# A change to a kernel

A Trainium2 kernel in Tile for eight cores. Each change is traced through the code before it is run; then its result is given, and at the end why.

## The inputs

From the reference program:

~~~python
kernel_name = 'mk_cond_seq_d2_seqx_r2_c563f6'
~~~

The reference program's inputs, by name, type and shape, before any split over the cores:

~~~text
x: bfloat16 [8, 512, 512]
cond_2048: bfloat16 [8, 1024]
mask_BxSx1_fk1: bfloat16 [8, 512, 1]
mask_BxS_ff1: bfloat16 [8, 512]
L0_cond_ln_w: bfloat16 [512]
L0_cond_ln_b: bfloat16 [512]
L0_cond_Wq: bfloat16 [512, 512]
L0_cond_bq: bfloat16 [512]
L0_cond_Wk: bfloat16 [512, 512]
L0_cond_bk: bfloat16 [512]
L0_cond_Wv: bfloat16 [512, 512]
L0_cond_bv: bfloat16 [512]
L0_cond_W_emb: bfloat16 [1024, 1024]
L0_cond_b_emb: bfloat16 [1024]
L0_cond_ln2_w: bfloat16 [512]
L0_cond_ln2_b: bfloat16 [512]
L0_cond_W_out: bfloat16 [512, 512]
L0_cond_b_out: bfloat16 [512]
L1_cond_norm_w: bfloat16 [512]
L1_cond_norm_b: bfloat16 [512]
L1_cond_q_w: bfloat16 [512, 512]
L1_cond_q_b: bfloat16 [512]
L1_cond_k_w: bfloat16 [512, 512]
L1_cond_k_b: bfloat16 [512]
L1_cond_v_w: bfloat16 [512, 512]
L1_cond_v_b: bfloat16 [512]
L1_cond_emb_w: bfloat16 [1024, 1024]
L1_cond_emb_b: bfloat16 [1024]
L1_cond_sb_norm_w: bfloat16 [512]
L1_cond_sb_norm_b: bfloat16 [512]
L1_cond_out_w: bfloat16 [512, 512]
L1_cond_out_b: bfloat16 [512]
~~~

## The kernel

This version passes the check below. Parts that the changes do not touch are left out, as marked.

~~~python
from concourse import bass, mybir
from concourse.libnrt import PhysicalAddress, get_dma_mask_from_physical, logical_to_physical_core_id
BF = mybir.dt.bfloat16
F32 = mybir.dt.float32
ALU = mybir.AluOpType
ACTF = mybir.ActivationFunctionType
AX = mybir.AxisListType
P = 128
T = 512
D = 512
NT = 4
EPS = 1e-5
# ... lines 13 to 21 left out
SAFE_SCORE2 = 3600.0
def kernel(tc, ins, outs):
    nc = tc.nc
    out = outs[0]
    V, S, G, PE = nc.vector, nc.scalar, nc.gpsimd, nc.tensor
    branch_engines = [mybir.EngineType.PE, mybir.EngineType.DVE, mybir.EngineType.Activation]
    import contextlib
    with contextlib.ExitStack() as ctx:
        cst = ctx.enter_context(tc.sbuf_pool(name="cst", bufs=1))
        wp = ctx.enter_context(tc.sbuf_pool(name="wp", bufs=1))
        act = ctx.enter_context(tc.sbuf_pool(name="act", bufs=1))
        rot = ctx.enter_context(tc.sbuf_pool(name="rot", bufs=2))
        fbk = ctx.enter_context(tc.sbuf_pool(name="fbk", bufs=1))
        psA = ctx.enter_context(tc.psum_pool(name="psA", bufs=2))
        psB = ctx.enter_context(tc.psum_pool(name="psB", bufs=4))
        def bank(dt=F32):
            if dt == F32:
                return psB.tile([P, 512], F32, name="bk", tag="bk")
            return psB.tile([P, 1024], BF, name="bkh", tag="bk")
        x_sb = act.tile([P, NT, D], BF, name="x_sb")
# ... lines 42 to 58 left out
        rowsA = cst.tile([16, P], BF, name="rowsA")
        rowsB = cst.tile([64, P], BF, name="rowsB")
        NA = load_rows(rowsA, ["L0_cond_ln_w", "L0_cond_ln_b", "mask_BxSx1_fk1", "L0_cond_bq"], nc.scalar, 0)
        def load_w(name, eng, pieces=2):
            w = wp.tile([P, 4, D], BF, name="w_" + name)
            src = ins[name].rearrange("(c p) d -> p c d", p=P)
# ... lines 65 to 73 left out
        m0bc = load_bc(ins["mask_BxSx1_fk1"].rearrange("o s q -> o (s q)"), "m0bc", nc.sync)
        wv0 = load_w("L0_cond_Wv", nc.sync, 1)
        bv0 = load_bc(ins["L0_cond_bv"].rearrange("(o d) -> o d", o=1), "bv0", nc.sync)
        wq0 = load_w("L0_cond_Wq", nc.sync, 1)
        bo0 = load_bc(ins["L0_cond_b_out"].rearrange("(o d) -> o d", o=1), "bo0", nc.sync)
        m1bc = load_bc(ins["mask_BxS_ff1"][:, :], "m1bc", nc.sync)
        bv1 = load_bc(ins["L1_cond_v_b"].rearrange("(o d) -> o d", o=1), "bv1", nc.sync)
        NB = load_rows(rowsB, ["mask_BxS_ff1", "cond_2048", "L0_cond_ln2_w", "L0_cond_ln2_b", "L0_cond_b_emb",
                               "L1_cond_norm_w", "L1_cond_norm_b", "L1_cond_q_b", "L1_cond_k_b",
                               "L1_cond_sb_norm_w", "L1_cond_sb_norm_b", "L1_cond_emb_b"], nc.sync, NA)
        def load_emb(name, eng):
            w = wp.tile([P, 8, 2 * D], BF, name="we_" + name, tag="we")
            src = ins[name].rearrange("(c p) d -> p c d", p=P)
            for i in range(4):
                eng.dma_start(out=w[:, 2 * i:2 * i + 2, :], in_=src[:, 2 * i:2 * i + 2, :])
            return w
        we0 = load_emb("L0_cond_W_emb", nc.sync)
        wo0 = load_w("L0_cond_W_out", nc.sync, 1)
        bq0r = cst.tile([1, D], BF, name="bq0r")
# ... lines 93 to 96 left out
        bo1 = load_bc(ins["L1_cond_out_b"].rearrange("(o d) -> o d", o=1), "bo1", nc.sync)
        we1 = load_emb("L1_cond_emb_w", nc.sync)
        wo1 = load_w("L1_cond_out_w", nc.sync, 1)
        region1 = tc.manual_schedule(engines={mybir.EngineType.PE, mybir.EngineType.Activation, mybir.EngineType.DVE,
                                              mybir.EngineType.Pool})
        ctx1 = contextlib.ExitStack()
        ctx1.enter_context(region1)
        warm = cst.tile([P, D], BF, name="warm")
        V.memset(warm[:], 0.0)
        mhalf = cst.tile([P, NT], F32, name="mhalf")
        V.memset(mhalf[:], -0.5)
        ones1 = cst.tile([1, P], BF, name="ones1")
# ... lines 109 to 114 stand in the diff
        G.memset(ident[:], 1.0)
        G.affine_select(out=ident[:], in_=ident[:], compare_op=ALU.is_equal, fill=0.0, base=0,
                        pattern=[[-1, P]], channel_multiplier=1)
        pair = cst.tile([P, 2], BF, name="pair")
# ... lines 119 to 137 stand in the diff
        def columns(rows, n, col):
            colp = bank(BF)
            PE.transpose(colp[:, :n], rows[:n, :], ident[:n, :n])
            S.activation(out=col[:], in_=colp[:, :n], func=ACTF.Copy)
        def cvs(name):
            a, r = where[name]
            return colA[:, a:a + r] if a < NA else colB[:, a - NA:a - NA + r]
# ... lines 145 to 164 stand in the diff
                    f(n_)
        def turned(z, tiles):
            wd = P * len(tiles)
            tps = []
            for c2 in range(2):
                tp = bank(BF)
                for ci in range(2):
                    c = 2 * c2 + ci
                    for i, t in enumerate(tiles):
                        PE.transpose(tp[:, ci * wd + i * P: ci * wd + (i + 1) * P], z[:, t, c * P:(c + 1) * P], ident[:])
                tps.append(tp)
            return tps
        def transposed(z, w, b, dst, tiles, only_act=False):
            wd = P * len(tiles)
            n0 = tiles[0] * P
            tps = turned(z, tiles)
            for c in (0, 2, 1, 3):
                src = tps[c // 2][:, (c % 2) * wd:(c % 2 + 1) * wd]
                d = dst[:, c, n0:n0 + wd]
                if c < 2 and not only_act:
                    V.tensor_scalar(out=d, in0=src, scalar1=w(c), scalar2=b(c), op0=ALU.mult, op1=ALU.add)
                else:
                    S.activation(out=d, in_=src, func=ACTF.Identity, scale=w(c), bias=b(c))
        def mask_weight(mbc, name, tag):
            mm = cst.tile([P, 1], F32, name="mm" + tag)
            V.tensor_reduce(out=mm[:], in_=mbc[:], axis=AX.X, op=ALU.max)
            em = cst.tile([P, NT], F32, name="em" + tag)
            V.tensor_scalar(out=em[:], in0=cvs(name), scalar1=mm[:], scalar2=1e6, op0=ALU.subtract, op1=ALU.mult)
            emb = cst.tile([P, NT], BF, name="embb" + tag)
            S.activation(out=emb[:], in_=em[:], func=ACTF.Exp)
            emv = cst.tile([P, NT], F32, name="emv" + tag)
            V.tensor_tensor(out=emv[:], in0=emb[:], in1=cvs(name), op=ALU.mult)
            return mm, emb, emv
        def value_bias(bv, emv, tag):
            bvm = act.tile([P, NT, D], BF, name="bvm" + tag, tag="bvm" + tag)
            for t in range(NT):
                G.tensor_tensor(out=bvm[:, t, :], in0=bv[:], in1=emv[:, t:t + 1].to_broadcast([P, D]), op=ALU.mult)
            return bvm
        def all_true(good, n, total, tag):
            rows = good.shape[0]
            fp = bank()
            PE.matmul(fp[0:1, :n], lhsT=onesc[:rows, :], rhs=good, start=True, stop=True)
            cnt = cst.tile([1, 1], F32, name="cnt" + tag)
            V.tensor_reduce(out=cnt[:], in_=fp[0:1, :n], axis=AX.X, op=ALU.add)
            flag = cst.tile([1, 1], mybir.dt.int32, name="flag" + tag)
            V.tensor_scalar(out=flag[:], in0=cnt[:], scalar1=total - 0.5, scalar2=None, op0=ALU.is_lt)
            return flag
        def unsafe(flag, label, engines=branch_engines):
            return tc.If(nc.values_load(flag[0:1, 0:1], engines=engines, min_val=0, max_val=1), label=label)
        def with_bias(src, bo, tag):
            xb = act.tile([P, NT, D], F32, name="xb" + tag, tag="xb")
            for t in range(NT):
                G.tensor_tensor(out=xb[:, t, :], in0=src[:, t, :], in1=bo[:], op=ALU.add)
            return xb
        z0 = act.tile([P, NT, D], BF, name="z0", tag="z")
        xnT = act.tile([P, 4, T], BF, name="xnT", tag="xnT")
        ek = act.tile([P, NT, D], BF, name="ek", tag="e1")
        vv = act.tile([P, NT, D], BF, name="vv", tag="e3")
        eqT = act.tile([P, 4, T], BF, name="eqT", tag="e2")
        sums = cst.tile([P, 36], F32, name="sums")
        rec = cst.tile([P, 36], F32, name="rec")
        y0 = act.tile([P, NT, D], BF, name="y0", tag="e4")
        lnw, lnb = (lambda c: cv("L0_cond_ln_w", c)), (lambda c: cv("L0_cond_ln_b", c))
        def key(t):
            kp = bank()
            for c in range(4):
                PE.matmul(kp[:], lhsT=xnT[:, c, t * P:(t + 1) * P], rhs=wk0[:, c, :], start=(c == 0), stop=(c == 3))
            S.activation(out=ek[:, t, :], in_=kp[:], func=ACTF.Exp)
        def query(j):
            qp = bank()
            for c in range(4):
                PE.matmul(qp[:], lhsT=wq0[:, c, j * P:(j + 1) * P], rhs=xnT[:, c, :], start=(c == 0), stop=(c == 3))
            S.activation(out=eqT[:, j, :], in_=qp[:], func=ACTF.Exp, bias=cv("L0_cond_bq", j))
        def value0(t):
            vp = bank()
            for c in range(4):
                PE.matmul(vp[:], lhsT=xnT[:, c, t * P:(t + 1) * P], rhs=wv0[:, c, :], start=(c == 0), stop=(c == 3))
            V.scalar_tensor_tensor(out=vv[:, t, :], in0=vp[:], scalar=emv0[:, t:t + 1], in1=bvm0[:, t, :], op0=ALU.mult, op1=ALU.add)
        n0 = [Norm(x_sb[:, t, :], z0[:, t, :], "a%d" % t) for t in range(NT)]
        n0[0].moments()
        n0[1].moments()
        n0[0].gathered()
        n0[1].gathered()
        n0[0].rstd()
        n0[1].rstd()
        n0[2].moments()
        n0[0].apply()
        n0[1].apply()
        n0[3].moments()
        n0[2].gathered()
# ... lines 255 to 310 stand in the diff
            mbhi = fbk.tile([1, T], BF, name="mbhi", tag="f_p")
            V.tensor_copy(out=mbhi[:], in_=mb[:])
            mblo = fbk.tile([1, T], BF, name="mblo", tag="f_lo")
            V.tensor_tensor(out=mblo[:], in0=mb[:], in1=mbhi[:], op=ALU.subtract)
            fmax = fbk.tile([P, 8], F32, name="fmax", tag="f_max")
            for j in range(4):
                kp = bank()
                for c in range(4):
                    PE.matmul(kp[:], lhsT=wk0[:, c, j * P:(j + 1) * P], rhs=xnT[:, c, :], start=(c == 0), stop=False)
                PE.matmul(kp[:], lhsT=ones1[:], rhs=mbhi[:], start=False, stop=False)
                PE.matmul(kp[:], lhsT=ones1[:], rhs=mblo[:], start=False, stop=True)
                V.tensor_reduce(out=fmax[:, j:j + 1], in_=kp[:], axis=AX.X, op=ALU.max, negate=True)
                fe = fbk.tile([P, T], BF, name="fe", tag="f_e")
                S.activation(out=fe[:], in_=kp[:], func=ACTF.Exp, bias=fmax[:, j:j + 1], accum_out=sums[:, j:j + 1])
                tp = bank(BF)
                for t in range(NT):
                    PE.transpose(tp[:, t * P:(t + 1) * P], fe[:, t * P:(t + 1) * P], ident[:])
                V.tensor_copy(out=ek[:, :, j * P:(j + 1) * P], in_=tp[:, :512].rearrange("p (t d) -> p t d", t=4))
            for t in range(NT):
                qp = bank()
                for c in range(4):
                    PE.matmul(qp[:], lhsT=xnT[:, c, t * P:(t + 1) * P], rhs=wq0[:, c, :], start=(c == 0), stop=False)
                PE.matmul(qp[:], lhsT=ones1[:], rhs=bq0r[:], start=False, stop=True)
                q3 = qp[:].rearrange("p (h d) -> p h d", h=8)
                fm = fbk.tile([P, 8], F32, name="fm", tag="f_max")
                V.tensor_reduce(out=fm[:], in_=q3, axis=AX.X, op=ALU.max)
                fq = fbk.tile([P, D], F32, name="fq", tag="f_q")
                V.tensor_tensor(out=fq[:].rearrange("p (h d) -> p h d", h=8), in0=q3,
                                in1=fm[:].unsqueeze(2).to_broadcast([P, 8, 64]), op=ALU.subtract)
                fe = fbk.tile([P, D], BF, name="feq", tag="f_e")
                S.activation(out=fe[:], in_=fq[:], func=ACTF.Exp)
                V.tensor_reduce(out=sums[:, 4 + 8 * t:12 + 8 * t], in_=fe[:].rearrange("p (h d) -> p h d", h=8), axis=AX.X, op=ALU.add)
                tp = bank(BF)
                for j in range(4):
                    PE.transpose(tp[:, j * P:(j + 1) * P], fe[:, j * P:(j + 1) * P], ident[:])
                V.tensor_copy(out=eqT[:, :, t * P:(t + 1) * P], in_=tp[:, :512].rearrange("p (j n) -> p j n", j=4))
                vp = bank()
                for c in range(4):
                    PE.matmul(vp[:], lhsT=xnT[:, c, t * P:(t + 1) * P], rhs=wv0[:, c, :], start=(c == 0), stop=(c == 3))
# ... lines 350 to 371 stand in the diff
                for c in range(8):
                    PE.matmul(ep[:, j:j + 1], lhsT=we[:, c, j * P:(j + 1) * P], rhs=silb[:, c:c + 1], start=(c == 0), stop=(c == 7))
            e = cst.tile([P, 8], F32, name="e" + tag)
            V.tensor_tensor(out=e[:], in0=ep[:, :8], in1=cvs(be), op=ALU.add)
            A = cst.tile([P, 4], F32, name="A" + tag)
            B = cst.tile([P, 4], F32, name="B" + tag)
            V.scalar_tensor_tensor(out=A[:], in0=e[:, 0:4], scalar=1.0, in1=cvs(lw), op0=ALU.add, op1=ALU.mult)
            V.scalar_tensor_tensor(out=B[:], in0=e[:, 0:4], scalar=1.0, in1=cvs(lb), op0=ALU.add, op1=ALU.mult)
            V.tensor_tensor(out=B[:], in0=B[:], in1=e[:, 4:8], op=ALU.add)
            return A, B
        class Stylize:
            def __init__(self, y, z, tiles, A, B, wo, res, dst, tag, halves=False):
                self.__dict__.update(y=y, z=z, tiles=tiles, A=A, B=B, wo=wo, res=res, dst=dst, tag=tag, halves=halves)
                self.w = len(tiles) * P
            def stats(self):
                self.nm = [Norm(self.y[:, t, :], self.z[:, t, :], self.tag + str(i)) for i, t in enumerate(self.tiles)]
                stats(*self.nm)
            def apply(self):
                for n_ in self.nm:
                    n_.apply()
            def turn(self):
                w, A, B = self.w, self.A, self.B
                self.sT = rot.tile([P, 4, w], BF, name="sT", tag="sT")
                tps = turned(self.z, self.tiles)
                tp = [tps[c // 2][:, (c % 2) * w:(c % 2 + 1) * w] for c in range(4)]
                if not self.halves:
                    for c in range(4):
                        S.activation(out=self.sT[:, c, :], in_=tp[c], func=ACTF.Silu, scale=A[:, c:c + 1], bias=B[:, c:c + 1])
                    return
                self.u = rot.tile([P, 4, w], BF, name="u", tag="u")
                for c in range(4):
                    V.tensor_scalar(out=self.u[:, c, :], in0=tp[c], scalar1=A[:, c:c + 1], scalar2=B[:, c:c + 1], op0=ALU.mult, op1=ALU.add)
            def gate(self):
                th = rot.tile([P, 4, self.w], BF, name="th", tag="th")
                S.activation(out=th[:], in_=self.u[:], func=ACTF.Tanh)
                V.scalar_tensor_tensor(out=self.sT[:], in0=th[:], scalar=1.0, in1=self.u[:], op0=ALU.add, op1=ALU.mult)
            def project(self, i):
                t = self.tiles[i]
                op = bank()
# ... lines 411 to 423 stand in the diff
            pp = bank()
            for c in range(4):
                PE.matmul(pp[:], lhsT=wq1[:, c, j * P:(j + 1) * P], rhs=xnT1[:, c, :], start=(c == 0), stop=(c == 3))
            q = rot.tile([P, T], BF, name="q", tag="q")
            V.tensor_scalar(out=q[:], in0=pp[:], scalar1=cv("L1_cond_q_b", j), scalar2=None, op0=ALU.add)
            for h in range(4):
                r = slice(32 * h, 32 * h + 32)
                if j == 0 and h % 2 == 1:
                    S.activation(out=qM[r, j, h, :], in_=q[r, :], func=ACTF.Copy)
                else:
                    V.tensor_copy(out=qM[r, j, h, :], in_=q[r, :])
            G.tensor_tensor(out=sqq[:, j, :], in0=q[:], in1=q[:], op=ALU.mult)
        def project_k(j):
            pp = bank()
            for c in range(4):
                PE.matmul(pp[:], lhsT=wk1[:, c, j * P:(j + 1) * P], rhs=xnT1[:, c, :], start=(c == 0), stop=(c == 3))
            if j == 0:
                S.activation(out=kT[:, j, :], in_=pp[:], func=ACTF.Identity, bias=cv("L1_cond_k_b", j))
            else:
                V.tensor_scalar(out=kT[:, j, :], in0=pp[:], scalar1=cv("L1_cond_k_b", j), scalar2=None, op0=ALU.add)
            G.tensor_tensor(out=sqk[:, j, :], in0=kT[:, j, :], in1=kT[:, j, :], op=ALU.mult)
# ... lines 445 to 472 stand in the diff
        mixed(3)
        n1[1].apply()
# ... lines 475 to 504 stand in the diff
        Ah1 = cst.tile([P, 4], F32, name="Ah1")
        Bh1 = cst.tile([P, 4], F32, name="Bh1")
        V.tensor_scalar(out=Ah1[:], in0=A1[:], scalar1=0.5, scalar2=None, op0=ALU.mult)
        V.tensor_scalar(out=Bh1[:], in0=B1[:], scalar1=0.5, scalar2=None, op0=ALU.mult)
        xb1 = with_bias(x1, bo1, "1")
        ctx1.close()
        y1 = act.tile([P, NT, D], BF, name="y1")
        z3 = act.tile([P, NT, D], BF, name="z3", tag="z")
        o_sb = act.tile([P, NT, D], BF, name="o_sb", tag="e4")
        recv = act.tile([P, 7, NT, D], BF, name="recv")
        def attention_true_max(tiles):
            mb = fbk.tile([P, T], F32, name="mb1", tag="f_q")
            V.tensor_scalar(out=mb[:], in0=m1bc[:], scalar1=mm1[:], scalar2=1e6, op0=ALU.subtract, op1=ALU.mult)
            fv = act.tile([P, NT, D], BF, name="fv", tag="e1")
            for t in range(NT):
                vp = bank()
                for c in range(4):
                    PE.matmul(vp[:], lhsT=xnT1[:, c, t * P:(t + 1) * P], rhs=wv1[:, c, :], start=(c == 0), stop=(c == 3))
                V.tensor_tensor(out=fv[:, t, :], in0=vp[:], in1=bv1[:], op=ALU.add)
                V.tensor_scalar(out=fv[:, t, :], in0=fv[:, t, :], scalar1=cv("mask_BxS_ff1", t), scalar2=None, op0=ALU.mult)
            with tc.For_i(0, 4, 1) as g:
                kg = kT[:, bass.ds(g, 1), :].rearrange("p o n -> p (o n)")
                for h in range(4):
                    qg = qM[:, bass.ds(g, 1), h, :].rearrange("p o n -> p (o n)")
                    for t in tiles:
                        sp_ = bank()
                        PE.matmul(sp_[:], lhsT=qg[:, t * P:(t + 1) * P], rhs=kg, start=True, stop=True)
# ... lines 532 to 534 left out
                        V.tensor_reduce(out=fm[:, 0:1], in_=fs[:], axis=AX.X, op=ALU.max, negate=True)
                        fe = fbk.tile([P, T], BF, name="fe1", tag="f_e")
                        S.activation(out=fe[:], in_=fs[:], func=ACTF.Exp, bias=fm[:, 0:1], accum_out=fm[:, 1:2])
                        tp = bank(BF)
                        for m in range(NT):
                            PE.transpose(tp[:, m * P:(m + 1) * P], fe[:, m * P:(m + 1) * P], ident[:])
                        fp = fbk.tile([P, T], BF, name="fp1", tag="f_p")
                        V.tensor_copy(out=fp[:], in_=tp[:, :512])
                        yp = bank()
                        for m in range(NT):
                            fvg = fv[:, m, :].rearrange("p (g h d) -> p g h d", g=4, h=4)[:, bass.ds(g, 1), h, :].rearrange("p o d -> p (o d)")
                            PE.matmul(yp[:, 0:32], lhsT=fp[:, m * P:(m + 1) * P], rhs=fvg, start=(m == 0), stop=(m == 3))
                        V.reciprocal(out=fm[:, 0:1], in_=fm[:, 1:2])
                        yg = y1[:, t, :].rearrange("p (g h d) -> p g h d", g=4, h=4)[:, bass.ds(g, 1), h, :].rearrange("p o d -> p (o d)")
                        V.tensor_scalar(out=yg, in0=yp[:, 0:32], scalar1=fm[:, 0:1], scalar2=None, op0=ALU.mult)
# ... lines 550 to 555 stand in the diff
                self.n = len(self.tiles)
                self.pt = None
            def alloc(self):
                if self.pt is None:
                    self.pt = rot.tile([P, 4, 4, self.n * P], BF, name="pt", tag="pt")
            def values(self, h):
                if h == 0:
                    self.yp = psB.tile([P, self.n, 4, 33], F32, name="yp", tag="bk")
                for i in range(self.n):
                    for m in range(4):
# ... lines 566 to 576 stand in the diff
            def scores(self):
                g, n = self.grp.g, self.grp.n
                n0, w = self.grp.tiles[0] * P, n * P
                self.st = psA.tile([P, 1024], F32, name="st", tag="st")
                hs = 512 // w
                for q in range(2):
                    if n == 2:
                        m, h0 = self.k, 2 * q
                    else:
                        m, h0 = 2 * self.k + q, 0
                    PE.matmul(self.st[:, 512 * q:512 * q + 512].rearrange("p (h n) -> p h n", h=hs), lhsT=kT[:, g, m * P:(m + 1) * P],
                              rhs=qM[:, g, h0:h0 + hs, n0:n0 + w], start=True, stop=True)
            def exp(self):
                self.grp.alloc()
                ms = 2 // self.grp.n
                S.activation(out=self.grp.pt[:, self.k * ms:(self.k + 1) * ms, :, :].rearrange("p m h n -> p (m h n)"), in_=self.st[:], func=ACTF.Exp)
        groups = [[Group(bi, g) for g in range(4)] for bi in range(len(blocks))]
        steps, done_at = [], {}
        for gs in groups:
            for grp in gs:
                for k in range(2 * grp.n):
                    steps.append(Step(grp, k))
# ... lines 599 to 605 stand in the diff
            for h in range(4):
                grp.values(h)
# ... lines 608 to 637 stand in the diff
            at(4, project_k, 2)
            at(7, project_q, 3)
# ... lines 640 to 647 stand in the diff
                    if grp.n == 2 and grp.g < 3:
                        for h in range(4):
                            at(k + h, grp.values, h)
                    else:
                        for h in range(4):
                            at(k + h // 2, grp.values, h)
            for bi in range(last):
                k = done_at[(bi, 3)] + 2
                fill[k][:0] = [(branch, (bi,)), (sty[bi].stats, ())]
                at(k + 1, sty[bi].apply)
                at(k + 2, sty[bi].turn)
                at(k + 4, sty[bi].gate)
                for i in range(len(blocks[bi])):
# ... lines 661 to 672 stand in the diff
                        steps[k + 2].scores()
                    for f, args in fill[k]:
                        f(*args)
# ... lines 676 to 686 stand in the diff
~~~

## The check

Each version is built for the chip and then run in the instruction-level simulator with its race detector on. The run must end, and the outputs must be finite and agree with the reference within bounds. A version can fail by a data race, a semaphore race, a deadlock, NaN or inf, wrong values, a read of memory that it has not written, or a refusal by the build. The simulator fills memory that was never written with NaN and refuses most reads of bytes that still belong to an earlier tile. Tile gives a tile its slot at its first write; tiles of one tag take their slots in the order in which the code first writes them, while other ready work may be reordered; a deadlock over slots is found when the kernel is built.

## Change 1, to the kernel above

~~~diff
--- before.py
+++ after.py
@@ -109,6 +109,8 @@
         V.memset(ones1[:], 1.0)
         onesc = cst.tile([P, 1], BF, name="onesc")
         V.memset(onesc[:], 1.0)
+        mean = cst.tile([P, P], BF, name="mean")
+        V.memset(mean[:], 1.0 / P)
         tiny = cst.tile([P, 1], F32, name="tiny")
         S.activation(out=tiny[:], in_=mhalf[:, 0:1], func=ACTF.Exp)
         ident = cst.tile([P, P], BF, name="ident")
@@ -119,19 +121,18 @@
         G.memset(pair[:], 0.0)
         for hh in range(2):
             G.memset(pair[64 * hh:64 * hh + 64, hh:hh + 1], 1.0)
-        heads = cst.tile([P, 4, 16], BF, name="heads")
+        heads = cst.tile([P, 4], BF, name="heads")
         G.memset(heads[:], 0.0)
-        hv = heads[:].rearrange("p j k -> p (j k)")
         for h in range(4):
-            G.memset(hv[32 * h:32 * h + 32, h:64:20], 1.0)
+            G.memset(heads[32 * h:32 * h + 32, h:h + 1], 1.0)
         att_bd = cst.tile([P, 4, P], BF, name="att_bd")
         V.memset(att_bd[:], 0.0)
         qM = act.tile([P, 4, 4, T], BF, name="qM")
         V.memset(qM[:, 0, :, :], 0.0)
         def keep_busy(n):
-            wps = psA.tile([P, 1024], F32, name="wps", tag="st")
+            wps = bank()
             for i in range(n):
-                PE.matmul(wps[:, 512 * (i % 2):512 * (i % 2) + 512], lhsT=warm[:, :P], rhs=warm[:], start=True, stop=True)
+                PE.matmul(wps[:], lhsT=warm[:, :P], rhs=warm[:], start=True, stop=True)
         keep_busy(15)
         colA = cst.tile([P, NA], F32, name="colA")
         colB = cst.tile([P, NB], F32, name="colB")
@@ -145,20 +146,25 @@
         def cv(name, c):
             return cvs(name)[:, c:c + 1]
         class Norm:
-            def __init__(self, src, z, tag):
-                self.src, self.z, self.tag = src, z, tag
+            def __init__(self, src, z, tag, zsrc=None, chunks=1):
+                self.src, self.z, self.tag, self.chunks = src, z, tag, chunks
+                self.zsrc = src if zsrc is None else zsrc
                 self.mv = rot.tile([P, 2], F32, name="mv", tag="mv" + tag)
-                self.st = rot.tile([P, 6], F32, name="stt", tag="stt" + tag)
+                self.st = rot.tile([P, chunks, 6], F32, name="stt", tag="stt" + tag)
                 self.rs = rot.tile([P, 1], F32, name="rs", tag="rs" + tag)
             def moments(self):
-                V.bn_stats(out=self.st[:], in_=self.src)
+                for k in range(self.chunks):
+                    self.chunk(k)
+            def chunk(self, k):
+                w = D // self.chunks
+                V.bn_stats(out=self.st[:, k, :], in_=self.src[:, k * w:(k + 1) * w])
             def gathered(self):
                 V.bn_aggr(out=self.mv[:], in_=self.st[:])
             def rstd(self):
                 V.tensor_scalar(out=self.mv[:, 1:2], in0=self.mv[:, 1:2], scalar1=EPS, scalar2=None, op0=ALU.add)
                 G.tensor_tensor(out=self.rs[:], in0=self.mv[:, 1:2], in1=mhalf[:, 0:1], op=ALU.pow)
             def apply(self):
-                V.tensor_scalar(out=self.z, in0=self.src, scalar1=self.mv[:, 0:1], scalar2=self.rs[:], op0=ALU.subtract, op1=ALU.mult)
+                V.tensor_scalar(out=self.z, in0=self.zsrc, scalar1=self.mv[:, 0:1], scalar2=self.rs[:], op0=ALU.subtract, op1=ALU.mult)
         def stats(*norms):
             for f in (Norm.moments, Norm.gathered, Norm.rstd):
                 for n_ in norms:
@@ -255,56 +261,79 @@
         n0[3].gathered()
         n0[2].rstd()
         n0[3].rstd()
+        columns(rowsA, NA, colA)
+        transposed(z0, lnw, lnb, xnT, [0, 1])
+        n0[2].apply()
+        n0[3].apply()
+        keep_busy(1)
+        key(0)
+        mm0, em0, emv0 = mask_weight(m0bc, "mask_BxSx1_fk1", "0")
+        bvm0 = value_bias(bv0, emv0, "0")
+        transposed(z0, lnw, lnb, xnT, [2, 3])
+        key(1)
+        key(2)
+        key(3)
         for j in (1, 2):
             G.memset(qM[:, j, :, :], 0.0)
-        columns(rowsA, NA, colA)
-        transposed(z0, lnw, lnb, xnT, [0, 1], True)
-        n0[2].apply()
-        n0[3].apply()
-        keep_busy(2)
-        transposed(z0, lnw, lnb, xnT, [2, 3])
-        key(0)
-        key(1)
-        mm0, em0, emv0 = mask_weight(m0bc, "mask_BxSx1_fk1", "0")
-        bvm0 = value_bias(bv0, emv0, "0")
+        value0(0)
         V.memset(qM[:, 3, :, :], 0.0)
-        key(2)
-        key(3)
+        value0(1)
+        sp = bank()
+        for j in range(4):
+            for t in range(NT):
+                PE.matmul(sp[:, j:j + 1], lhsT=ek[:, t, j * P:(j + 1) * P], rhs=em0[:, t:t + 1], start=(t == 0), stop=(t == 3))
+        V.tensor_copy(out=sums[:, 0:4], in_=sp[:, 0:4])
+        V.reciprocal(out=rec[:, 0:4], in_=sums[:, 0:4])
+        value0(2)
+        value0(3)
         query(0)
+        columns(rowsB, NB, colB)
         query(1)
-        columns(rowsB, NB, colB)
+        def mix_k():
+            ap_ = bank()
+            for j in range(4):
+                for t in range(NT):
+                    PE.matmul(ap_[:, j * P:(j + 1) * P], lhsT=ek[:, t, j * P:(j + 1) * P], rhs=vv[:, t, j * P:(j + 1) * P],
+                              start=(t == 0), stop=(t == 3))
+            ap3 = ap_[:].rearrange("p (j l) -> p j l", j=4)
+            for hh in range(2):
+                sl = slice(64 * hh, 64 * hh + 64)
+                V.tensor_tensor(out=att_bd[sl, :, sl], in0=ap3[sl, :, sl],
+                                in1=rec[sl, 0:4].unsqueeze(2).to_broadcast([64, 4, 64]), op=ALU.mult)
+        def mixed(t):
+            yp = bank()
+            for j in range(4):
+                PE.matmul(yp[:, j * P:(j + 1) * P], lhsT=eqT[:, j, t * P:(t + 1) * P], rhs=att_bd[:, j, :], start=True, stop=True)
+            V.tensor_tensor(out=y0[:, t, :].rearrange("p (h d) -> p h d", h=8), in0=yp[:].rearrange("p (h d) -> p h d", h=8),
+                            in1=rec[:, 4 + 8 * t:12 + 8 * t].unsqueeze(2).to_broadcast([P, 8, 64]), op=ALU.mult)
+        mix_k()
+        mm1, em1, emv1 = mask_weight(m1bc, "mask_BxS_ff1", "1")
+        bvm1 = value_bias(bv1, emv1, "1")
         query(2)
-        mm1, em1, emv1 = mask_weight(m1bc, "mask_BxS_ff1", "1")
         sig = cst.tile([P, 8], F32, name="sig")
         S.activation(out=sig[:], in_=cvs("cond_2048"), func=ACTF.Tanh, scale=0.5)
         V.tensor_scalar(out=sig[:], in0=sig[:], scalar1=1.0, scalar2=0.5, op0=ALU.add, op1=ALU.mult)
         silb = cst.tile([P, 8], BF, name="silb")
         V.tensor_tensor(out=silb[:], in0=sig[:], in1=cvs("cond_2048"), op=ALU.mult)
         query(3)
-        xb0 = with_bias(x_sb, bo0, "0")
-        sp = bank()
+        va = act.tile([P, NT, 16, 33], BF, name="va")
+        for t in range(NT):
+            G.tensor_copy(out=va[:, t, :, 32:33], in_=em1[:, t:t + 1].unsqueeze(2).to_broadcast([P, 16, 1]))
+        keep_busy(2)
+        sq_ = bank()
         for j in range(4):
             for t in range(NT):
-                PE.matmul(sp[:, j:j + 1], lhsT=ek[:, t, j * P:(j + 1) * P], rhs=em0[:, t:t + 1], start=(t == 0), stop=(t == 3))
-        V.tensor_copy(out=sums[:, 0:4], in_=sp[:, 0:4])
-        V.reciprocal(out=rec[:, 0:4], in_=sums[:, 0:4])
-        value0(0)
-        sq_ = bank()
-        for t in range(NT):
-            for j in range(4):
                 o = t * 8 + 2 * j
                 PE.matmul(sq_[:, o:o + 2], lhsT=eqT[:, j, t * P:(t + 1) * P], rhs=pair[:], start=True, stop=True)
         V.tensor_copy(out=sums[:, 4:36], in_=sq_[:, 0:32])
         good = cst.tile([P, 36], BF, name="good")
         low = cst.tile([P, 36], BF, name="low")
+        V.reciprocal(out=rec[:, 4:36], in_=sums[:, 4:36])
         V.tensor_scalar(out=low[:], in0=sums[:], scalar1=SAFE_LO, scalar2=None, op0=ALU.is_gt)
+        mixed(0)
         V.scalar_tensor_tensor(out=good[:], in0=sums[:], scalar=SAFE_HI, in1=low[:], op0=ALU.is_lt, op1=ALU.mult)
-        value0(1)
-        value0(2)
         flag0 = all_true(good[:], 36, 36.0 * P, "0")
-        V.reciprocal(out=rec[:, 4:36], in_=sums[:, 4:36])
-        value0(3)
-        bvm1 = value_bias(bv1, emv1, "1")
+        mixed(1)
         with unsafe(flag0, "l0"):
             mb = fbk.tile([1, T], F32, name="mb", tag="f_s")
             V.tensor_scalar(out=mb[:], in0=m0bc[0:1, :], scalar1=mm0[0:1, :], scalar2=1e6, op0=ALU.subtract, op1=ALU.mult)
@@ -350,22 +379,9 @@
                 V.tensor_tensor(out=vv[:, t, :], in0=vp[:], in1=bv0[:], op=ALU.add)
                 V.tensor_scalar(out=vv[:, t, :], in0=vv[:, t, :], scalar1=cv("mask_BxSx1_fk1", t), scalar2=None, op0=ALU.mult)
             V.reciprocal(out=rec[:], in_=sums[:])
-        ap_ = bank()
-        for j in range(4):
-            for t in range(NT):
-                PE.matmul(ap_[:, j * P:(j + 1) * P], lhsT=ek[:, t, j * P:(j + 1) * P], rhs=vv[:, t, j * P:(j + 1) * P],
-                          start=(t == 0), stop=(t == 3))
-        ap3 = ap_[:].rearrange("p (j l) -> p j l", j=4)
-        for hh in range(2):
-            sl = slice(64 * hh, 64 * hh + 64)
-            V.tensor_tensor(out=att_bd[sl, :, sl], in0=ap3[sl, :, sl],
-                            in1=rec[sl, 0:4].unsqueeze(2).to_broadcast([64, 4, 64]), op=ALU.mult)
-        def mixed(t):
-            yp = bank()
-            for j in range(4):
-                PE.matmul(yp[:, j * P:(j + 1) * P], lhsT=eqT[:, j, t * P:(t + 1) * P], rhs=att_bd[:, j, :], start=True, stop=True)
-            V.tensor_tensor(out=y0[:, t, :].rearrange("p (h d) -> p h d", h=8), in0=yp[:].rearrange("p (h d) -> p h d", h=8),
-                            in1=rec[:, 4 + 8 * t:12 + 8 * t].unsqueeze(2).to_broadcast([P, 8, 64]), op=ALU.mult)
+            mix_k()
+            mixed(0)
+            mixed(1)
         def conditioning(we, be, lw, lb, tag):
             ep = bank()
             for j in range(8):
@@ -411,13 +427,19 @@
                 for c in range(4):
                     PE.matmul(op[:], lhsT=self.sT[:, c, i * P:(i + 1) * P], rhs=self.wo[:, c, :], start=(c == 0), stop=(c == 3))
                 V.tensor_tensor(out=self.dst(t), in0=op[:], in1=self.res(t), op=ALU.add)
+            def begin(self, out, i, res, bo, cols):
+                PE.matmul(out, lhsT=mean[:], rhs=bo[:, cols], start=True, stop=False)
+                PE.matmul(out, lhsT=ident[:], rhs=res[:, self.tiles[i], cols], start=False, stop=False)
+            def finish(self, out, i, cols):
+                for c in range(4):
+                    PE.matmul(out, lhsT=self.sT[:, c, i * P:(i + 1) * P], rhs=self.wo[:, c, cols], start=False, stop=(c == 3))
         def value(t):
             vp = bank()
             for c in range(4):
                 PE.matmul(vp[:], lhsT=xnT1[:, c, t * P:(t + 1) * P], rhs=wv1[:, c, :], start=(c == 0), stop=(c == 3))
             V.scalar_tensor_tensor(out=va[:, t, :, 0:32], in0=vp[:].rearrange("p (h d) -> p h d", h=16), scalar=emv1[:, t:t + 1],
                                    in1=bvm1[:, t, :].rearrange("p (h d) -> p h d", h=16), op0=ALU.mult, op1=ALU.add)
-        nrm = cst.tile([16, 2], F32, name="nrm")
+        nrm = cst.tile([P, 2], BF, name="nrm")
         sqq = act.tile([P, 4, T], BF, name="sqq", tag="e1")
         sqk = act.tile([P, 4, T], BF, name="sqk", tag="e3")
         def project_q(j):
@@ -445,28 +467,37 @@
         def norms(i):
             np_ = bank()
             for j in range(4):
-                PE.matmul(np_[0:16, :], lhsT=heads[:, j, :], rhs=(sqq, sqk)[i][:, j, :], start=(j == 0), stop=(j == 3))
-            V.tensor_reduce(out=nrm[:, i:i + 1], in_=np_[0:16, :], axis=AX.X, op=ALU.max)
-        def bound():
-            bnd = cst.tile([16, 1], F32, name="bnd")
-            V.tensor_tensor(out=bnd[:], in0=nrm[:, 0:1], in1=nrm[:, 1:2], op=ALU.mult)
-            good1 = cst.tile([16, 1], BF, name="good1")
-            V.tensor_scalar(out=good1[:], in0=bnd[:], scalar1=SAFE_SCORE2, scalar2=None, op0=ALU.is_lt)
-            return good1
+                for t in range(NT):
+                    o = 16 * j + 4 * t
+                    PE.matmul(np_[:, o:o + 4], lhsT=(sqq, sqk)[i][:, j, t * P:(t + 1) * P], rhs=heads[:], start=True, stop=True)
+            V.tensor_reduce(out=nrm[:, i:i + 1], in_=np_[:, :64], axis=AX.X, op=ALU.max)
+        def bound_rows():
+            bp = bank()
+            for i in range(2):
+                PE.matmul(bp[0:1, i * P:(i + 1) * P], lhsT=nrm[:, i:i + 1], rhs=ident[:], start=True, stop=True)
+            nm = cst.tile([1, 2], F32, name="nm")
+            V.tensor_reduce(out=nm[:], in_=bp[0:1, :2 * P].rearrange("o (i p) -> o i p", i=2), axis=AX.X, op=ALU.max)
+            bnd = cst.tile([1, 1], F32, name="bnd")
+            V.tensor_tensor(out=bnd[:], in0=nm[:, 0:1], in1=nm[:, 1:2], op=ALU.mult)
+            ok = cst.tile([1, 1], F32, name="ok")
+            V.tensor_scalar(out=ok[:], in0=bnd[:], scalar1=SAFE_SCORE2, scalar2=None, op0=ALU.is_lt)
+            flag = cst.tile([1, 1], mybir.dt.int32, name="flag1")
+            V.tensor_scalar(out=flag[:], in0=ok[:], scalar1=0.5, scalar2=None, op0=ALU.is_lt)
+            return flag
         x1 = act.tile([P, NT, D], BF, name="x1")
         z1 = act.tile([P, NT, D], BF, name="z1", tag="z")
         z2 = act.tile([P, NT, D], BF, name="z2", tag="z2")
         xnT1 = act.tile([P, 4, T], BF, name="xnT1", tag="xnT")
         kT = act.tile([P, 4, T], BF, name="kT", tag="e2")
-        va = act.tile([P, NT, 16, 33], BF, name="va")
-        for t in range(NT):
-            G.tensor_copy(out=va[:, t, :, 32:33], in_=em1[:, t:t + 1].unsqueeze(2).to_broadcast([P, 16, 1]))
         S.activation(out=tiny[:], in_=rec[:, 0:1], func=ACTF.Silu)
         n1 = [Norm(y0[:, t, :], z1[:, t, :], "b%d" % t) for t in range(NT)]
-        sa = Stylize(y0, z1, [0, 1], None, None, wo0, lambda t: xb0[:, t, :], lambda t: x1[:, t, :], "b")
-        sb = Stylize(y0, z1, [2, 3], None, None, wo0, lambda t: xb0[:, t, :], lambda t: x1[:, t, :], "b")
-        mixed(0)
-        mixed(1)
+        sa = Stylize(y0, z1, [0, 1], None, None, wo0, None, None, "b")
+        sb = Stylize(y0, z1, [2, 3], None, None, wo0, None, None, "b")
+        opa = psA.tile([P, 1024], F32, name="opa", tag="st")
+        opb = psA.tile([P, 1024], F32, name="opb", tag="st")
+        full = slice(0, D)
+        halves = [slice(0, 512), slice(512, 1024)]
+        n2 = [Norm((opa, opb)[t // 2][:, halves[t % 2]], z2[:, t, :], "c%d" % t, zsrc=x1[:, t, :]) for t in range(NT)]
         stats(n1[0], n1[1])
         mixed(2)
         n1[0].apply()
@@ -475,30 +506,35 @@
         A0, B0 = conditioning(we0, "L0_cond_b_emb", "L0_cond_ln2_w", "L0_cond_ln2_b", "0")
         sa.A = sb.A = A0
         sa.B = sb.B = B0
-        keep_busy(4)
+        for i in range(2):
+            sa.begin(opa[:, halves[i]], i, x_sb, bo0, full)
         sa.turn()
         stats(n1[2], n1[3])
-        keep_busy(5)
+        keep_busy(4)
         n1[2].apply()
         n1[3].apply()
-        sa.project(0)
-        sa.project(1)
+        for i in range(2):
+            sa.finish(opa[:, halves[i]], i, full)
+        for i in range(2):
+            sb.begin(opb[:, halves[i]], i, x_sb, bo0, full)
         sb.turn()
-        n2 = [Norm(x1[:, t, :], z2[:, t, :], "c%d" % t) for t in range(NT)]
         stats(n2[0], n2[1])
-        keep_busy(3)
-        sb.project(0)
+        keep_busy(4)
+        for t in (0, 1):
+            S.activation(out=x1[:, t, :], in_=n2[t].src, func=ACTF.Copy)
         n2[0].apply()
         n2[1].apply()
-        sb.project(1)
+        sb.finish(opb[:, halves[0]], 0, full)
+        sb.finish(opb[:, halves[1]], 1, full)
+        stats(n2[2], n2[3])
+        for t in (2, 3):
+            S.activation(out=x1[:, t, :], in_=n2[t].src, func=ACTF.Copy)
         S.activation(out=tiny[:], in_=sb.sT[:, 3, 0:1], func=ACTF.Exp)
         lnw1, lnb1 = (lambda c: cv("L1_cond_norm_w", c)), (lambda c: cv("L1_cond_norm_b", c))
-        stats(n2[2], n2[3])
         transposed(z2, lnw1, lnb1, xnT1, [0, 1], True)
         n2[2].apply()
         n2[3].apply()
         A1, B1 = conditioning(we1, "L1_cond_emb_b", "L1_cond_sb_norm_w", "L1_cond_sb_norm_b", "1")
-        keep_busy(4)
         value(0)
         value(1)
         transposed(z2, lnw1, lnb1, xnT1, [2, 3])
@@ -550,6 +586,7 @@
         od = out.rearrange("b (t p) d -> p b t d", p=P)
         blocks = [[0, 1], [2], [3]]
         last = len(blocks) - 1
+        nlast = Norm(y1[:, 3, :], z3[:, 3, :], "e", chunks=4)
         class Group:
             def __init__(self, bi, g):
                 self.bi, self.g, self.tiles = bi, g, blocks[bi]
@@ -566,11 +603,15 @@
                         mm = PE.matmul(self.yp[:, i, h, :], lhsT=self.pt[:, m, h, i * P:(i + 1) * P], rhs=va[:, m, self.g * 4 + h, :],
                                   start=(m == 0), stop=(m == 3))
                 if h == 3:
+                    self.normalize()
+            def normalize(self):
                     rc = rot.tile([P, self.n, 4, 1], F32, name="rc", tag="rc")
                     V.reciprocal(out=rc[:], in_=self.yp[:, :, :, 32:33])
                     for i, t in enumerate(self.tiles):
                         V.tensor_tensor(out=y1[:, t, self.g * P:(self.g + 1) * P].rearrange("p (h d) -> p h d", h=4), in0=self.yp[:, i, :, 0:32],
                                         in1=rc[:, i, :, :].to_broadcast([P, 4, 32]), op=ALU.mult)
+                    if self.bi == last:
+                        nlast.chunk(self.g)
         class Step:
             def __init__(self, grp, k):
                 self.grp, self.k = grp, k
@@ -599,7 +640,7 @@
                 done_at[(grp.bi, grp.g)] = len(steps) - 1
         NS = len(steps)
         fill = {k: [] for k in range(NS + 8)}
-        flag1, good1s = [], []
+        flag1 = []
         def at(k, f, *args):
             fill[k].append((f, args))
         def values_all(grp):
@@ -608,30 +649,47 @@
         def branch(bi):
             with unsafe(flag1[0], "l1_%d" % bi, mybir.ALL_ENGINES):
                 attention_true_max(blocks[bi])
+                if bi == last:
+                    nlast.moments()
         sty = [Stylize(y1, z3, tiles, A1 if bi == last else Ah1, B1 if bi == last else Bh1, wo1,
                        lambda t: xb1[:, t, :], lambda t: o_sb[:, t, :], "d%d" % bi, halves=bi < last)
                for bi, tiles in enumerate(blocks)]
-        with tc.collective(replica_groups=[list(range(8))], shared_outs=[recv[:]], sems=len(blocks)) as cc:
+        with tc.collective(replica_groups=[list(range(8))], shared_outs=[recv[:]], sems=len(blocks) + 1) as cc:
             def gather(bi):
                 tiles = blocks[bi]
                 sl = slice(tiles[0], tiles[-1] + 1)
+                split = bi == last
+                def slot(mask):
+                    return bi + 1 if split and mask != 0xffff else bi
                 for arm in tc.SwitchCoreId([mybir.EngineType.Pool, mybir.EngineType.SP]):
                     rank = arm.logical % 8
                     root = logical_to_physical_core_id(arm.logical - rank, arm.node_id_4, trn_type="TRN2")
                     if rank == 0:
-                        total = sum(bin(get_dma_mask_from_physical(
-                            logical_to_physical_core_id(arm.logical + r, arm.node_id_4, trn_type="TRN2"), root)).count("1")
-                            for r in range(1, 8))
+                        masks = {r: get_dma_mask_from_physical(
+                            logical_to_physical_core_id(arm.logical + r, arm.node_id_4, trn_type="TRN2"), root) for r in range(1, 8)}
                         if bi == 0:
                             cc.wait_entry_barrier(synchronizes=[recv[:]])
                         nc.sync.dma_start(out=od[:, 0, sl, :], in_=o_sb[:, sl, :])
-                        cc.wait_inc(cc.sems[bi], total, acquire=[recv[:, :, sl, :]])
-                        for t in tiles:
-                            nc.sync.dma_start(out=od[:, 1:8, t, :], in_=recv[:, :, t, :])
+                        for k in (bi, bi + 1):
+                            ranks = [r for r in masks if slot(masks[r]) == k]
+                            if not ranks:
+                                continue
+                            runs = []
+                            for r in ranks:
+                                if runs and runs[-1][1] == r:
+                                    runs[-1][1] = r + 1
+                                else:
+                                    runs.append([r, r + 1])
+                            cc.wait_inc(cc.sems[k], sum(bin(masks[r]).count("1") for r in ranks),
+                                        acquire=[recv[:, a - 1:b - 1, sl, :] for a, b in runs])
+                            for a, b in runs:
+                                for t in tiles:
+                                    nc.sync.dma_start(out=od[:, a:b, t, :], in_=recv[:, a - 1:b - 1, t, :])
                     else:
                         pa = PhysicalAddress.from_phys(root)
-                        cc.remote_dma(recv[:, rank - 1, sl, :], o_sb[:, sl, :], remote_sem=cc.sems[bi], pid=pa.pnc,
-                                      routing_id=pa.rid, dma_engine_mask=get_dma_mask_from_physical(arm.pa.phys, root))
+                        mask = get_dma_mask_from_physical(arm.pa.phys, root)
+                        cc.remote_dma(recv[:, rank - 1, sl, :], o_sb[:, sl, :], remote_sem=cc.sems[slot(mask)], pid=pa.pnc,
+                                      routing_id=pa.rid, dma_engine_mask=mask)
             at(0, project_q, 1)
             at(1, project_k, 1)
             at(3, project_q, 2)
@@ -640,8 +698,7 @@
             at(8, project_k, 3)
             at(11, norms, 0)
             at(12, norms, 1)
-            at(13, lambda: good1s.append(bound()))
-            at(15, lambda: flag1.append(all_true(good1s[0][:], 1, 16.0, "1")))
+            at(14, lambda: flag1.append(bound_rows()))
             for gs in groups:
                 for grp in gs:
                     k = done_at[(grp.bi, grp.g)]
@@ -661,12 +718,12 @@
                     at(k + 5 + i, sty[bi].project, i)
                 at(k + 5 + len(blocks[bi]) - 1, gather, bi)
             with tc.manual_schedule(engines={mybir.EngineType.PE, mybir.EngineType.Activation, mybir.EngineType.DVE}):
+                project_k(0)
                 project_q(0)
-                project_k(0)
                 value(2)
-                value(3)
                 steps[0].scores()
                 steps[1].scores()
+                value(3)
                 for k in range(NS):
                     steps[k].exp()
                     if k + 2 < NS:
@@ -676,11 +733,19 @@
                 for k in range(NS, NS + 8):
                     for f, args in fill[k]:
                         f(*args)
-                keep_busy(9)
+                ops = [bank(), bank()]
+                cols = [slice(0, 256), slice(256, 512)]
+                for k in range(2):
+                    sty[last].begin(ops[k][:, :256], 0, x1, bo1, cols[k])
+                keep_busy(7)
                 branch(last)
                 S.activation(out=tiny[:], in_=groups[last][3].pt[:, 3, 3, 0:1], func=ACTF.Silu)
-                sty[last].stats()
-                sty[last].apply()
+                nlast.gathered()
+                nlast.rstd()
+                nlast.apply()
                 sty[last].turn()
-                sty[last].project(0)
+                for k in range(2):
+                    sty[last].finish(ops[k][:, :256], 0, cols[k])
+                V.tensor_copy(out=o_sb[:, 3, cols[0]], in_=ops[0][:, :256])
+                S.activation(out=o_sb[:, 3, cols[1]], in_=ops[1][:, :256], func=ACTF.Copy)
                 gather(last)
~~~

### Trace

1. Hunks in order.
 - Setup: new `mean` [P,P] BF = 1/128. `heads` shrinks to [P,4]. `keep_busy` moves from psA tag "st" to `bank()` (psB tag "bk").
 - `Norm`: gains `zsrc` and `chunks`, and `stt` is [P,chunks,6].
 - Layer 0: reordered. `mix_k`, `mixed(0)` and `mixed(1)` run before the If and again inside it. `va` moves up, `xb0` goes.
 - `Stylize`: `begin`/`finish` accumulate bias and residual in PSUM.
 - `norms`/`bound_rows`: token-major, and `nrm` is [P,2] BF.
 - Layer 0 output: `opa`, `opb` in psA "st", `n2` reads PSUM, and `x1` is copied by ScalarE.
 - `nlast`: four chunks of y1 row 3.
 - `gather`: `sems=len(blocks)+1`, with the last block split by mask.
 - Tail: `ops` in two psB banks, `begin` before `branch(last)`, `finish` after.

2. PSUM space. psA holds 2 slots of 1024 F32 = 4 KiB, so 4 banks; psB holds 4 one-bank slots. The total stays 8. `keep_busy` writes one 512-column bank, and no engine reads it, so its slot frees after its last matmul. Had it stayed on "st" it would compete with `opa`/`opb`; it does not now.

3. Reordered inputs: does anything read before its writer? `columns(rowsA, ...)` precedes `transposed` (lnw in colA), `mask_weight(m0bc, ...)` and `query` (`L0_cond_bq`). `emv0` and `bvm0` are set before `value0(0)`. `sp` reads `ek` after `key(3)`, and `rec[:, 0:4]` is written before `mix_k`. `columns(rowsB, ...)` precedes `mm1, em1, emv1 = ...` and the `cond_2048` read. `va`'s column 32 is filled from `em1` afterwards. `rec[:, 4:36]` is written just before `mixed(0)`. Each read has an earlier writer.

4. Does the If leave stale results? If it is taken, `ek`, `eqT`, `vv` and `sums` are rewritten, then `V.reciprocal(out=rec[:], in_=sums[:])`, then `mix_k(); mixed(0); mixed(1)`. `mixed(2)` and `mixed(3)` follow the If and read the final `att_bd`. All those engines (PE, DVE, Activation) are in `branch_engines`. The off-diagonal zeros of `att_bd` are not overwritten, because both runs write only `att_bd[sl, :, sl]`. Both paths agree.

5. Slots of tags. `sqq` takes "e1" after `ek`, `sqk` takes "e3" after `vv`, `kT` takes "e2" after `eqT`. The last readers (`mix_k` in the If, `mixed(3)`) stand earlier in code. `y0` now starts "e4" earlier, and `o_sb` follows it only in layer 1. `xb0` was the earlier "xb" tile, and only `xb1` remains. None of these tiles waits on a later reader.

6. `begin`: `matmul(out, lhsT=mean[:], rhs=bo[:, cols], start=True, stop=False)`. The sum over 128 partitions of bo/128 is bo, since 1/128 is exact in bf16 and bo is broadcast. Could bo be F32 beside a BF lhsT? The body of `load_bc` is left out. The sibling loads put weights and mask rows into BF tiles through `nc.sync` and `nc.scalar`, and the Trainium skill's DMA page says casting belongs to GpSimd-issued DMAs only. So the DRAM data seen is bf16, and a plain copy of it is BF. The residual goes through `ident`, exactly.

7. Accumulation flags. `opa[:, 0:512]` and `opa[:, 512:1024]` are separate banks. For i=0 `begin` starts bank 0, for i=1 bank 1; other matmuls then run in psB banks; `finish` adds four with `start=False`. The Trainium skill's PSUM page says `first_mm` clears the bits of the whole bank, so the question is whether another start falls in that bank while it is open. None does: turns, `conditioning` and `keep_busy` hold psB slots. In the tail `ops[0]` and `ops[1]` are two separate banks. `norms` starts 16 matmuls of 4 columns in one bank, but each is a complete group, so only bits are cleared and data stays.

8. `opa` readers: `bn_stats` on DVE and a Copy on ACT read the same bank. Could they collide? Tile orders two engines on one bank of a tensor. `x1` tiles 0,1 are copied before `n2[0].apply()`, whose `zsrc` is x1; tiles 2,3 likewise, and `n2[2].apply()` comes later. `steps[0].scores()` needs a slot of "st" and waits for those reads, all earlier in code. Closed.

9. Tail deadlock: `ops` hold 2 of 4 psB slots. `keep_busy(7)` takes one and frees it. In `branch(last)`, `sp_`, `tp` and `yp` come one after another; `tp` is copied out before `yp` is written, and the write of `fs` from `sp_` stands in left-out lines ahead of the reduction that reads `fs`. Two free slots serve. `turned` then needs exactly two: 2 + 2 = 4. The last group's `yp` is released by `normalize` before. `finish` follows the Silu reads in code order. The count fits with none to spare.

10. `nlast`: chunk(g) reads `y1[:, 3, 128g:128g+128]` right after `normalize` writes those four heads, for g = 0, 1, 2, 3. All four run in the fill before `branch(last)`, and a taken branch redoes all with `nlast.moments()`. `bn_aggr` takes [P,4,6] of equal 128-wide chunks. `apply` writes `z3[:, 3, :]`, which `turn` reads.

11. `norms`: [128 tokens x 4] at o = 16j+4t; j=0,t=0 gives 0, j=3,t=3 gives 60..63, all 64 written and all reduced. `sqq` and `sqk` finish at steps 7 and 8, norms run at 11 and 12, `bound_rows` at 14, and the first branch comes at 15+2 = 17. The two matmuls give [1,128] rows, reduced over a [1,2,128] view to [1,2]. The product of maxima is at least every per-head product up to bf16 rounding, so the flag only grows stricter. A BF output of a max loses a rounding, accumulates nothing. The flag is int32 [1,1], as `values_load` had.

12. `gather`: bi=0 and bi=1 give `slot` = bi, so k = bi+1 has no ranks and is skipped; sems 0 and 1. For bi=2, senders with mask 0xffff use sem 2, the others sem 3, four sems in all. The root's `masks[r]` uses the same function and the same core pair as the sender's `mask`, so each wait sums exactly the bits its ranks add. Runs such as [1,4) map to recv rows 0..2, each inside `acquire`. No wait can be met by another block's increment. `o_sb[:, 3, :]` is written in two halves, by DVE and ACT, before the send.

13. Weighing. The tightest new access is the `ops` pair held open across `branch(last)` and `turned`; the 2 + 2 count and the separate banks close it. What remains open is a builder rule on the BF max or the unseen `load_bc` dtype, and no printed line points to failure there. The forecast is a pass.

Verdict before the run: it passes the check (chance of passing: 80 in 100).

### Result

The version deadlocked.

~~~text
concourse.bass_interp.DeadlockException: Deadlock detected!
Tile bk_3564 (needed by I-3560, BassTileConditionalBlock from kernel.py::650) is waiting for a slot of tag 'bk' (without tag= or offset=, a tile's tag is its name) of pool 'psB' (bufs=4); only 2 of that tag's slots are held (by bk_3532, bk_3533), but this control-flow block can't start until as many are free as its body uses.
If the tiles on a line above must be live at the same time, raise bufs= for their tag or give some of them another tag.
Core 0, ins I-3696, InstActivation from kernel.py::742 deadlocked waiting for instruction I-3560, BassTileConditionalBlock from kernel.py::650 to start in instruction I-3696
Core 0, ins I-3697, InstBNStatsAggregate from kernel.py::162 deadlocked waiting for instruction I-3695, InstBNStats from kernel.py::160 to complete in instruction I-3697
Core 0, ins I-3697, InstBNStatsAggregate from kernel.py::162 deadlocked waiting for instruction I-3692, InstBNStats from kernel.py::160 to complete in instruction I-3697
Core 0, ins I-3697, InstBNStatsAggregate from kernel.py::162 deadlocked waiting for instruction I-3560, BassTileConditionalBlock from kernel.py::650 to start in instruction I-3697
Core 0, ins I-3698, InstTensorScalarPtr from kernel.py::164 deadlocked waiting for instruction I-3697, InstBNStatsAggregate from kernel.py::162 to complete in instruction I-3698
Core 0, ins I-3699, InstTensorTensor from kernel.py::165 deadlocked waiting for instruction I-3698, InstTensorScalarPtr from kernel.py::164 to complete in instruction I-3699
Core 0, ins I-3699, InstTensorTensor from kernel.py::165 deadlocked waiting for instruction I-3697, InstBNStatsAggregate from kernel.py::162 to complete in instruction I-3699
Core 0, ins I-3700, InstTensorScalarPtr
~~~

## Trying a fix

The message says that bk_3564, needed by the conditional block I-3560, finds only 2 of the 4 'bk' slots held, by bk_3532 and bk_3533, yet the block cannot start until as many are free as its body uses. The held pair matches `ops = [bank(), bank()]`: `begin` writes both before `branch(last)`, and `finish` and the final copies release them only after it. `attention_true_max` draws `vp`, `sp_`, `tp` and `yp` from the same tag, so its reservation exceeds the two left; step 9 counted only tiles live at once. The later waits, from I-3696 on, follow from I-3560; the message is cut at I-3700. A repair can keep the open sums off 'bk' across the branch. Both "st" slots of `psA` fall idle after the last `exp`; moving the pair there keeps the early `begin`. The printed earlier branches carry no 'bk' tile across.

~~~diff
--- before.py
+++ after.py
@@ -734,5 +734,5 @@
                     for f, args in fill[k]:
                         f(*args)
-                ops = [bank(), bank()]
+                ops = [psA.tile([P, 1024], F32, name="ops", tag="st") for _ in range(2)]
                 cols = [slice(0, 256), slice(256, 512)]
                 for k in range(2):
~~~

All four 'bk' slots can now drain before the block starts. The two new tiles fill psA's 2 slots, after the last two steps' scores have been read by `exp`, and nothing printed needs "st" later. Space stays at 8 banks, and each open sum keeps its own bank. The remaining risks are a use of "st" in left-out lines and a race or value fault that the deadlock hid, chiefly in the split gather; the first is unlikely. Chance of passing: 85 in 100.

The patched version passed the check.

The patched version passed, though it was not run on a chip. The run confirms that freeing "bk" of the two open tiles lets the block start. It does not show how many slots the body needs. The patch cures the fault and keeps the early `begin`, at the price of holding both slots of "st" to the final copies. The printed body never uses "st"; the try named the left-out lines as its open guess.

## Why change 1 failed

The rule that decides the case comes from the message: a control-flow block starts only when as many slots of a tag are free as its whole body uses. Two were not enough; the exact number is not printed. Before the change nothing was held there: `keep_busy(9)` used tag "st", and `sty[last].project(0)` took its bank after the branch.

The build stops while the instructions are being ordered, so no program exists and nothing reaches a chip.

The trace in hindsight. Step 9 went to the right place and closed it wrongly: "Two free slots serve." It replayed `sp_`, `tp` and `yp` one after another, without `vp`, let each reuse a slot freed earlier in the body, and assumed that slots are handed out inside the block as in straight-line code. A `tc.If` is scheduled with everything inside it as one discrete unit, which should have raised the question of what must be free at entry; the exact entry rule comes from the message.

Step 9's "2 + 2 = 4" for `turned` was sound but came after the place that fails. Step 13 repeated the false closure as the reason for a pass. In the patched version `turned` has all four slots of "bk" to draw on.

To carry over. When a change keeps tiles open across a `tc.If` or another control-flow block, count the slots of each tag that the block's whole body needs against those free at its entry, since the block starts as one unit and cannot wait for a tile released only behind it.
